# A change to a kernel

A Trainium2 kernel in raw Bass. Each change is traced through the code before it is run; then its result is given, and at the end why.

## The inputs

From the reference program:

~~~python
kernel_name = 'mk_gps_d1_gnn_r8_dc9ed9'
~~~

The reference program's inputs, by name, type and shape:

~~~text
x: float32 [6250, 256]
src: int32 [100000]
dst: int32 [100000]
L0_gnn_W: float32 [256, 256]
L0_gnn_b: float32 [256]
L0_mix_wq: float32 [256, 256]
L0_mix_bq: float32 [256]
L0_mix_wk: float32 [256, 256]
L0_mix_bk: float32 [256]
L0_mix_wv: float32 [256, 256]
L0_mix_bv: float32 [256]
L0_mix_wo: float32 [256, 256]
L0_mix_bo: float32 [256]
L0_ffn_gate_w: float32 [256, 8]
L0_ffn_gate_b: float32 [8]
L0_ffn_w1: float32 [8, 256, 1024]
L0_ffn_b1: float32 [8, 1024]
L0_ffn_w2: float32 [8, 1024, 256]
L0_ffn_b2: float32 [8, 256]
~~~

## The kernel

This version passes the check below. Parts that the changes do not touch are left out, as marked.

~~~python
from contextlib import ExitStack
import concourse.bass as bass
from concourse import mybir
F32 = mybir.dt.float32
F16 = mybir.dt.float16
I32 = mybir.dt.int32
ALU = mybir.AluOpType
ACT = mybir.ActivationFunctionType
AX = mybir.AxisListType.X
P = 128
# ... lines 11 to 16 stand in the diff
N = 6250
NT = -(-N // P)
# ... lines 19 to 21 left out
G = 4
RQ = 7
FIRST = 4
RING = RQ * G
# ... lines 26 to 34 left out
OQ = 4
EARLY = 4
NB = 4
BATCHES = -(-NT // NB)
ESTG = 1024
NX = 8
F = 1024
FC = F // P
CAP = 977
SLOTS = 1024
JOBS = SLOTS // P
LO = 2048.0
ROW = D + 4
C_RSTD, C_NMR, C_PRB, C_TOK = D, D + 1, D + 2, D + 3
RB = 6
RING_X = -(-(RQ - FIRST) * G * D // DX) - 1
LAG = RQ - 2
KB = 4
# ... lines 53 to 59 stand in the diff
PLANNED = J0 + LEAD
JB = 4
FB = 4
PB = 8
GW = D + NX
# ... lines 65 to 68 left out
def gps_block(nc, x, src, dst, gnn_w, gnn_b, wq, bq, wk, bk, wv, bv, wo, bo,
              gate_w, gate_b, w1, b1, w2, b2, out):
    table = nc.dram_tensor("table", [NT * P, 2 * D], F16).ap()
    rows = nc.dram_tensor("rows", [NX * SLOTS + P, ROW], F32).ap()
# ... lines 73 to 76 left out
    with ExitStack() as ctx:
        def sb(name, shape, dt=F32):
            return ctx.enter_context(nc.sbuf_tensor(name, shape, dt))
# ... lines 80 to 83 left out
        w2s = sb("w2s", [P, NX * FC * D])
        tall = w2s[:, 0:NT * D].bitcast(F16).rearrange("p (t d) -> p t d", d=2 * D)
# ... lines 86 to 106 left out
        shared = sb("shared", [P, FIRST * G * D + NT * DX])
        x0 = FIRST * G * D
        gathered = shared[:, 0:RING * D].bitcast(F16).rearrange("p (s d) -> p s d", d=2 * D)
        dif = shared[:, 0:NB * D].rearrange("p (b d) -> p b d", d=D)
        xall = shared[:, x0:x0 + NT * DX].rearrange("p (t d) -> p t d", d=DX)
        at = [RING * D]
        def part_of(n):
            at[0] += n
# ... lines 115 to 121 stand in the diff
        cols = part_of(2 * D)
        st, xjt = cols[:, 0:D], cols[:, D:2 * D]
        hs = part_of(F).rearrange("p (c n) -> p c n", c=FC)
        y = part_of(3 * D).rearrange("p (a d) -> p a d", a=3)
# ... lines 126 to 129 left out
        tb = part_of(D)
        xres = part_of(D)
        set0 = RING * D + DK * GW + D
        gs = shared[:, set0:set0 + DK * DX].rearrange("p (k n) -> p k n", k=DK)
        gt = shared[:, set0 + 600:set0 + 600 + DK * D].rearrange("p (k n) -> p k n", k=DK)
        ksr = shared[:, set0 + 1200:set0 + 1200 + D]
# ... lines 136 to 152 stand in the diff
        gbs = sb("gbs", [P, NX])
        ident = sb("ident", [P, P])
        tri = sb("tri", [P, P])
        c16 = sb("c16", [P, 4, P], F16)
        zero16, ones16, tri16 = c16[:, 0, :], c16[:, 1, :], c16[:, 2, :]
        any16 = c16[:, :, :].rearrange("p a b -> p (a b)")
# ... lines 159 to 176 left out
        onehot = sb("onehot", [P, OQ, G, P], F16)
        sel_f = onehot[:, :, :, :].rearrange("p a b c -> p (a b c)").bitcast(F32)
        tile_iota = sb("tile_iota", [P, P])
        mv = sel_f[:, 0:2 * NT].rearrange("p (t a) -> p t a", a=2)
        rstd = sel_f[:, 2 * NT:3 * NT]
# ... lines 182 to 190 stand in the diff
        row_at = sb("row_at", [P, RB], I32)
        jtok = sb("jtok", [P, FB], I32)
        lg = sb("lg", [P, 5, NX])
# ... lines 194 to 205 left out
        pA = bank("pA")
        pD = bank("pD")
        pT = bank("pT")
        pQ = bank("pQ")
        pH0 = bank("pH0")
# ... lines 211 to 223 stand in the diff
        x_in = [sem(f"x_in{i}") for i in range(BATCHES)]
        block = ctx.enter_context(nc.Block())
# ... lines 226 to 232 left out
            def mark(self, ins):
                ins.then_inc(self.s, 1)
                self.n += 1
            def wait(self):
                self.eng.wait_ge(self.s, self.at + self.n)
        def hold(eng, name):
            eng.sem_inc(S[name], 1)
# ... lines 240 to 257 left out
        def _(sp):
# ... lines 259 to 278 left out
            sp.wait_ge(S["e_copied"], 2)
            sp.dma_start(wks[:, :, 0:D], wk.rearrange("(k p) n -> p k n", p=P)).then_inc(S["w_late"], 16)
            sp.dma_start(wks[:, :, D:GW], gate_w.rearrange("(k p) n -> p k n", p=P)).then_inc(S["w_late"], 16)
            sp.dma_start(wvs, wv.rearrange("(k p) n -> p k n", p=P)).then_inc(S["w_late"], 16)
            sp.dma_start(bks, bk.partition_broadcast(P)).then_inc(S["w_late"], 16)
            tab_v = table.rearrange("(t p) d -> t p d", p=P)
            for i in range(BATCHES):
                t0, n = i * NB, len(batch_tiles(i))
                sp.wait_ge(S["ln_lo"], t0 + n)
                sp.dma_start(tab_v[t0:t0 + n, :, :].rearrange("t p d -> p t d"), tall[:, t0:t0 + n, :]).then_inc(S["tab_st"], 16)
            with nc.allow_non_contiguous_dma(reason="bias columns"):
                sp.dma_start(b1s[:, :], b1.rearrange("e (c p) -> p (e c)", p=P)).then_inc(S["w_more"], 16)
                sp.dma_start(bqs[:, :], bq.rearrange("(k p) -> p k", p=P)).then_inc(S["w_more"], 16)
            sp.dma_start(wqs[:, :, :], wq.rearrange("(k p) n -> p k n", p=P)).then_inc(S["w_more"], 16)
            sp.dma_start(bvs[0:1, :], bv.rearrange("(a n) -> a n", a=1)).then_inc(S["w_more"], 16)
            sp.dma_start(gbs[:, :], gate_b.partition_broadcast(P)).then_inc(S["w_more"], 16)
            sp.wait_ge(S["rows_z"], 2)
            for i in range(1, NX):
# ... lines 297 to 303 stand in the diff
                hold(sp, "sp_hold")
                if last:
                    sp.dma_start(xres[0:LAST, :], x[(NT - 1) * P:N, :]).then_inc(S["xr_in"], 16)
                else:
                    sp.dma_start(xres, x_t[bass.ds(t, 1), :, :].rearrange("t p d -> p (t d)")).then_inc(S["xr_in"], 16)
            def store_x1(t, last=False):
# ... lines 310 to 313 left out
                else:
                    sp.dma_start(out_t[bass.ds(t, 1), :, :].rearrange("t p d -> p (t d)"),
                                 rows_sb[:, bass.ds(t % RB, 1), 0:D].rearrange("p a d -> p (a d)")).then_inc(S["row_st"], 16)
# ... lines 317 to 319 left out
            def load_rows(j, scattered, first=False):
# ... lines 321 to 330 left out
                sp.dma_start(jrow[:, bass.ds(j % JB, 1), :].rearrange("p a d -> p (a d)"),
                             rows_t[bass.ds(tile, 1), :, :].rearrange("t p d -> p (t d)")).then_inc(S["j_in"], 16)
            def load_weights(j, first=False):
                e = load_plan(sp, j, 1)
                for h, (used, name) in enumerate((("h0_ps", "w1a_in"), ("h1_ps", "w1b_in"))):
# ... lines 336 to 338 left out
                    sp.dma_start(w1b[:, h, :, :], w1_v[bass.ds(e * DK, DK), :, h * 512:h * 512 + 512].rearrange("k p f -> p k f")).then_inc(S[name], 16)
            def load_bias(j, first=False):
                e = load_plan(sp, j, 1)
                if not first:
# ... lines 343 to 349 stand in the diff
                    load_rows(t - T0 + 2, t * 16 - 16, rows == "first")
                if not isinstance(t, int) or t + 1 < NT:
                    load_res(t + 1, isinstance(t, int) and t + 1 == NT - 1)
                if weights:
# ... lines 354 to 366 stand in the diff
            for t in range(NT - 2, END):
                step(t)
# ... lines 369 to 378 left out
            sp.wait_ge(S["fin_sc"], end * 16 + 32)
# ... lines 380 to 382 left out
        def _(g):
            g.memset(edges[:, 0:ESTG].bitcast(I32), int(PAD_DST)).then_inc(S["e_padded"], 1)
            g.memset(edges[:, ESTG:2 * ESTG].bitcast(I32), 0).then_inc(S["e_padded"], 1)
            g.memset(xall[:, NT - 1, 0:D], 0.0).then_inc(S["x_pad"], 1)
            g.iota(iota_i, [[1, P]], base=0, channel_multiplier=0).then_inc(S["iota_ok"], 1)
            g.iota(chunk_i[:, :], [[P, EBLK]], base=0, channel_multiplier=1).then_inc(S["iota_ok"], 1)
            g.memset(ident[:, :], 0.0).then_inc(S["consts"], 1)
            g.memset(tri[:, :], 1.0).then_inc(S["consts"], 1)
            g.memset(c16[:, 1:4, :], 1.0).then_inc(S["consts"], 1)
            g.memset(zero16, 0.0).then_inc(S["consts"], 1)
# ... lines 393 to 402 stand in the diff
                            pattern=[[1, P]], channel_multiplier=-1).then_inc(S["ident_ok"], 1)
            g.wait_ge(S["rows_z"], 2)
            g.dma_start(rows_t[0:JOBS, :, :].rearrange("s p d -> p s d"),
                        empty.rearrange("p (a d) -> p a d", a=1).broadcast_to([P, JOBS, ROW])).then_inc(S["scat_done"], 16)
            g.dma_start(rows_t[NX * JOBS, :, :], empty).then_inc(S["fin_sc"], 16)
            for i in range(BATCHES):
                g.wait_ge(S["ln_rs"], i + 1)
                for t in batch_tiles(i)[0:HALF_B]:
                    g.tensor_scalar(xall[:, t, 0:D], xall[:, t, 0:D], mv[:, t, 0:1], rstd[:, t:t + 1],
                                    ALU.subtract, ALU.mult).then_inc(S["ln_xn"], 1)
# ... lines 413 to 423 left out
                g.sem_inc(S["fin_free"], 1)
# ... lines 425 to 457 left out
                g.sem_inc(S["relayed"], 1)
# ... lines 459 to 461 left out
            def gather(i, q, tile=None, tend=None, done_r=None):
                s = q % RQ
                first = isinstance(i, int) and i == 0
# ... lines 465 to 500 left out
            end = g.value_load(last_job, min_val=J0, max_val=J0 + NX * JOBS)
            with g.Fori(NT - T0, end + 1) as j:
# ... lines 503 to 517 stand in the diff
                a.activation(std[:, t0:t0 + n], mv[:, t0:t0 + n, 1], ACT.Sqrt, bias=eps[:, 0:1]).then_inc(S["ln_std"], 1)
            def columns_out(t):
                a.wait_ge(S["xt_ps"], t + 1)
# ... lines 521 to 530 stand in the diff
                if t < NT:
                    high(t)
                    if t % NB == NB - 1 and t // NB + 2 < BATCHES:
                        std_(t // NB + 2)
# ... lines 535 to 538 left out
                if t == 3 * NB:
                    for w, b in enumerate((pH0, pH1)):
                        a.wait_ge(S["gw_wide"], w + 1)
                        a.activation(turned_w[:, w, :, :].rearrange("p k n -> p (k n)"), b[:, :], ACT.Copy).then_inc(S["gw_sb"], 1)
# ... lines 543 to 556 left out
            a.activation(gt[:, :, :].rearrange("p k n -> p (k n)"), pY[:, :], ACT.Copy)
            a.activation(ksr[0:1, :], pX[0:1, 0:D], ACT.Copy).then_inc(S["gt_ok"], 1)
# ... lines 559 to 567 stand in the diff
                a.activation(ss, pA[:, 0:D], ACT.Copy, scale=rdeg[:, 0:1]).then_inc(S["ah_ok"], 1)
            def query(t, den=True):
                if isinstance(t, int) and t == 0:
                    a.wait_ge(S["qd_ps"], 1)
                else:
                    a.wait_ge(S["qf_ok"], t)
                    a.sem_inc(S["act_hold"], 1)
# ... lines 575 to 579 left out
            def divisor(t):
                a.wait_ge(S["qd_ps"], t + 2)
                a.activation(qn, pQ[:, D:2 * D], ACT.Identity, bias=eps[:, 1:2]).then_inc(S["dn_ok"], 1)
            def deviation(t):
                a.wait_ge(S["st_ok"], t + 1)
                a.activation(sd[:, 0:1], sc[:, 1:2], ACT.Sqrt, bias=eps[:, 0:1]).then_inc(S["sd_ok"], 1)
            def softmax(t):
                a.wait_ge(S["nmx_ok"], t + 1)
                a.activation(lg[:, 1, :], lg[:, 0, :], ACT.Exp, bias=sc[:, 4:5], accum_out=sc[:, 5:6]).then_inc(S["ex_ok"], 1)
            def job_rows(j):
                a.wait_ge(S["j_in"], j * 16 + 16)
                a.sem_inc(S["act_hold"], 1)
                a.activation(xj, jrow[:, j % JB, 0:D], ACT.Identity,
                             scale=jrow[:, j % JB, C_RSTD:C_RSTD + 1],
                             bias=jrow[:, j % JB, C_NMR:C_NMR + 1]).then_inc(S["xj_ok"], 1)
            def columns(t, node, job):
                a.wait_ge(S["t_ps"], t + 1)
                lo, hi = 0 if node else D, 2 * D if job else D
                a.activation(cols[:, lo:hi], pT[:, lo:hi], ACT.Copy).then_inc(S["t_sb"], 1)
            def hidden(j):
                e = load_plan(a, j, 1)
                for h, (name, ph) in enumerate((("h0_ps", pH0), ("h1_ps", pH1))):
                    a.wait_ge(S[name], j + 1)
# ... lines 603 to 609 stand in the diff
                    ready(t)
                if inner or t + 1 < NT:
                    query(t + 1)
                if inner or t < NT:
                    divisor(t)
                if turn:
                    job_rows(t - T0 + 1)
                if inner or 1 <= t <= NT:
# ... lines 618 to 626 stand in the diff
                step(t, False, False)
            step(T0 - 1, True, False)
            with a.Fori(T0, NT - 1) as t:
                step(t)
# ... lines 631 to 641 left out
        def _(pe):
            pe.wait_ge(S["ident_ok"], 2)
            def turn_edges(a):
                pe.wait_ge(S["e_f32"], a + 1)
# ... lines 646 to 648 left out
                ins.then_inc(S["e_ps"], 1)
            def turn(t):
# ... lines 651 to 657 left out
            for t in range(NT):
                turn(t)
                if t == NB:
# ... lines 661 to 666 stand in the diff
                                ins = pe.transpose(b[:, i * D + k * P:i * D + (k + 1) * P], w[:, k, i * P:(i + 1) * P], ident[:, :])
                        ins.then_inc(S["gw_wide"], 1)
                if t == 5 * NB:
                    pe.wait_ge(S["gw_sb"], 2)
                    pe.wait_ge(S["gc_in"], 1)
                    for w in range(2):
                        for k in range(DK):
# ... lines 674 to 680 stand in the diff
                    ins.then_inc(S["gc_ps"], 1)
            pe.wait_ge(S["e_bound"], 1)
            for a in range(2):
                ins = pe.transpose(pX[0:NT, a * P:(a + 1) * P], bounds[:, a, :], ident[:, :])
            ins.then_inc(S["e_bt"], 1)
            pe.wait_ge(S["e_lohi"], 1)
# ... lines 687 to 690 left out
            pe.matmul(pX[0:NT, 0:1], new_row[0:1, 0:NT], ident[0:1, 0:1], start=True, stop=True).then_inc(S["e_newps"], 1)
# ... lines 692 to 698 left out
            pe.wait_ge(S["w_late"], 16 * 4)
# ... lines 700 to 706 left out
            def sum_keys(t, b, rows_n=P, last=False):
                pe.wait_ge(S["kk_ok"], t + 1)
                for k in range(DK):
                    ins = pe.matmul(gp[k][:, 0:DX], kr[0:rows_n, b, k * P:(k + 1) * P], xall[0:rows_n, t, :], start=False, stop=last)
# ... lines 711 to 717 stand in the diff
                def load_span(t):
                    return pe.value_load(words[0:1, bass.ds(t, 1)], min_val=1, max_val=EQ * NT * PACK)
                def add(f, final):
                    n = pe.snap(pair_r)
                    pe.wait_ge(S["relayed"], f + 1)
# ... lines 723 to 736 stand in the diff
                    pe.reg_mov(now_r, lo)
                    pe.reg_mov(last_r, lo + w % PACK - 1)
                    at_ = pe.snap(at_r)
                    with pe.If(at_ < lo):
                        with pe.Fori(at_, lo) as f:
                            pe.wait_ge(S["relayed"], f + 1)
# ... lines 743 to 749 stand in the diff
                        add(now, False)
                        pe.reg_add(now_r, now_r, 1)
                        pe.sem_inc(S["pe_hold"], 1)
                def sum_rest():
                    now, last = pe.snap(now_r), pe.snap(last_r)
                    with pe.If(now < last):
                        with pe.Fori(now, last) as f:
                            add(f, False)
                        pe.sem_inc(S["pe_hold"], 1)
# ... lines 759 to 771 left out
                def project_sum(t):
                    pe.wait_ge(S["t_sb"], t + 1)
                    pe.sem_inc(S["pe_hold"], 1)
                    pe.wait_ge(S["qn_ok"], t + 1)
                    if not isinstance(t, int) or t >= 1:
# ... lines 777 to 783 stand in the diff
                    return ins
                def count(t):
# ... lines 786 to 788 left out
                    for c, m in ((GW, tri16), (GW + NX, ones16)):
                        pe.matmul(pX[:, c:c + NX], m, oh16[:, :], start=True, stop=False)
                        ins = pe.matmul(pX[:, c:c + NX], ones16, cnt16[:, :], start=False, stop=True)
# ... lines 792 to 803 stand in the diff
                    for h in range(2):
                        pe.wait_ge(S["w1b_in" if h else "w1a_in"], j * 16 + 16)
                        for c in range(FC // 2):
# ... lines 807 to 810 left out
                def turn_sums(t):
                    pe.wait_ge(S["s_ok"], t + 1)
                    pe.sem_inc(S["pe_hold"], 1)
# ... lines 814 to 816 left out
                def turn_rows(j):
                    pe.wait_ge(S["xj_ok"], j + 1)
                    pe.sem_inc(S["pe_hold"], 1)
# ... lines 820 to 822 left out
                def step(t, turn=True, work=True, out_=True):
                    inner = not isinstance(t, int)
                    if inner or 1 <= t <= NT:
                        ins = project_sum(t - 1)
                    else:
                        pe.wait_ge(S["t_sb"], t)
                    if inner or 2 <= t:
                        ins = count(t - 2)
                    if inner or t >= 1:
                        ins.then_inc(S["px_ps"], 1)
                    if inner or t < NT:
                        pe.wait_ge(S["qf_ok"], t + 1)
                        pe.sem_inc(S["pe_hold"], 1)
                        if inner or t + 1 < NT:
                            query(t + 1)
                        divisor(t).then_inc(S["qd_ps"], 1)
                    if out_:
                        expert(t - T0 - 1)
                    if work:
                        hidden(t - T0)
                    if inner or t < NT:
                        ins = turn_sums(t)
                    if turn:
                        ins = turn_rows(t - T0 + 1)
                    ins.then_inc(S["t_ps"], 1)
                    if inner or t + 1 < NT:
                        sum_start(load_span(t + 1))
                        sum_rest()
# ... lines 851 to 860 left out
                        pe.sem_inc(S["slots"], RQ - FIRST)
# ... lines 862 to 904 left out
                with pe.Fori(0, n - 1) as i:
# ... lines 906 to 908 left out
                    pe.sem_inc(S["pe_hold"], 1)
# ... lines 910 to 914 left out
                pe.sem_inc(S["pe_hold"], 1)
# ... lines 916 to 918 left out
        def _(v):
            c = Chain(v, S["dve_c"])
            v.wait_ge(S["iota_ok"], 2)
# ... lines 922 to 924 left out
            c.mark(v.memset(cnt16[:, :], 0.0))
# ... lines 926 to 932 stand in the diff
            c.mark(v.memset(pst[:, 2, NX:NX + 1], 0.0))
            def edge_values(a):
                v.wait_ge(S[("e_dst", "e_src")[a]], 48)
                v.tensor_copy(edge_f(a).rearrange("p b e -> p (b e)"), edge_f(a).bitcast(I32).rearrange("p b e -> p (b e)")).then_inc(S["e_f32"], 1)
            def edge_limits():
                v.wait_ge(S["e_f32"], 2)
# ... lines 939 to 943 left out
            def edge_columns(a):
                v.wait_ge(S["e_ps"], a + 1)
# ... lines 946 to 948 left out
                v.tensor_copy(t[:, 512:ECP], b1_[:, 0:ECP - 512]).then_inc(S["e_copied"], 1)
# ... lines 950 to 953 left out
            def rest(t):
# ... lines 955 to 981 stand in the diff
                v.wait_ge(x_in[i], 16)
                for j, t in enumerate(batch_tiles(i)):
                    ins = v.bn_stats(stats[:, i % 2, j, :], xall[:, t, 0:D])
                c(ins)
                moments(i)
            for i in range(BATCHES):
# ... lines 988 to 991 left out
                for t in batch_tiles(i)[HALF_B:]:
                    v.tensor_scalar(xall[:, t, 0:D], xall[:, t, 0:D], mv[:, t, 0:1], rstd[:, t:t + 1],
                                    ALU.subtract, ALU.mult).then_inc(S["ln_xv"], 1)
# ... lines 995 to 997 left out
                for j in range(NB):
                    if i + 2 < BATCHES and j < len(batch_tiles(i + 2)):
                        ins = v.bn_stats(stats[:, i % 2, j, :], xall[:, (i + 2) * NB + j, 0:D])
                    if i > 0:
                        rest((i - 1) * NB + j)
                if i + 2 < BATCHES:
                    c(ins)
                    moments(i + 2)
# ... lines 1006 to 1011 stand in the diff
                if i == 3:
# ... lines 1013 to 1038 left out
            v.sem_inc(S["e_bound"], 1)
# ... lines 1040 to 1049 left out
            v.sem_inc(S["e_lohi"], 1)
# ... lines 1051 to 1069 left out
            def keys(t, b):
                v.wait_ge(S["k_ps"], t + 1)
                c.mark(v.scalar_tensor_tensor(xgs[:, t, :], keys_ps(t)[:, D:GW], std[:, t:t + 1], xgs[:, t, :], ALU.mult, ALU.add))
                v.tensor_tensor(kb[:, b, :], keys_ps(t)[:, 0:D], bks, ALU.add).then_inc(S["kb_ok"], 1)
# ... lines 1074 to 1080 stand in the diff
                v.reg_mov(pair_r, 1)
                def one_hot(ch, wait=True):
                    n = v.snap(pair_r)
                    if wait:
                        v.wait_ge(S["oh_slots"], n)
                    v.tensor_tensor(onehot[:, n % OQ, :, :],
                                    tile_iota[:, :].rearrange("p (a n) -> p a n", a=1).broadcast_to([P, G, P]),
                                    dst_t[:, bass.ds(ch % EQ * G, G)].rearrange("p (g a) -> p g a", a=1).broadcast_to([P, G, P]),
                                    ALU.is_equal).then_inc(S["oh_ready"], 1)
# ... lines 1090 to 1102 left out
                        v.sem_inc(S["dve_hold"], 1)
# ... lines 1104 to 1107 left out
                        v.sem_inc(S["dve_hold"], 1)
# ... lines 1109 to 1111 left out
                    v.sem_inc(S["dve_hold"], 1)
                    p = part("tile_c", t)
# ... lines 1114 to 1121 left out
                def shares(t):
# ... lines 1123 to 1128 left out
                    assert k.n == K["share_c"]
                    v.tensor_tensor(qn, qf, qn, ALU.mult).then_inc(S["qn_ok"], 1)
                def degrees(t):
# ... lines 1132 to 1143 stand in the diff
                    v.wait_ge(S["ah_ok"], t + 1)
# ... lines 1145 to 1164 stand in the diff
                    hold(v, "dve_hold")
# ... lines 1166 to 1172 stand in the diff
                    assert k.n == K["x1_c"]
                    hold(v, "dve_hold")
                    v.bn_aggr(sc[:, 0:2], stats[:, 0, 0, :]).then_inc(S["st_ok"], 1)
                def route(t):
# ... lines 1177 to 1185 left out
                    v.tensor_scalar(sc[:, 4:5], sc[:, 3:4], -1.0, None, ALU.mult).then_inc(S["nmx_ok"], 1)
# ... lines 1187 to 1223 left out
                def post(j):
                    k = part("post_c", j)
                    y1, mask, yc = y[:, 0, :], y[:, 1, :].bitcast(I32), y[:, 2, :]
                    same = fin[:, j % FB, :]
                    v.wait_ge(S["y_ps"], j + 1)
                    v.sem_inc(S["dve_hold"], 1)
                    v.wait_ge(S["b2_in"], j * 16 + 16)
                    v.sem_inc(S["dve_hold"], 1)
                    v.tensor_tensor(y1, pY[:, 0:D], b2r, ALU.add).then_inc(S["y_sb"], 1)
                    v.wait_ge(S["y_sb"], j + 1)
                    v.sem_inc(S["dve_hold"], 1)
                    k(v.tensor_scalar(y1, y1, jrow[:, j % JB, C_PRB:C_PRB + 1], None, ALU.mult))
                    v.wait_ge(S["fin_free"], j + 1)
                    v.sem_inc(S["dve_hold"], 1)
# ... lines 1238 to 1245 left out
                    v.tensor_tensor(fin[:, j % FB, :], yc, jrow[:, j % JB, 0:D], ALU.add).then_inc(S["fin_ok"], 1)
                    v.wait_ge(S["fin_ok"], j + 1)
                    v.sem_inc(S["j_free"], 1)
                def step(t, planned=True, job=True):
                    inner = not isinstance(t, int)
                    if inner or t < NT:
                        late()
                        degrees(t)
                    if inner or t + 1 < NT:
                        next_tile(t)
                    if inner or t < NT:
                        combine(t)
                    if inner or 1 <= t <= NT:
                        node_out(t - 1)
                    if inner or t >= 2:
                        place(t - 2)
                    if planned:
                        plan(t - T0 + LEAD, 1.0 if isinstance(t, int) and t == END - 1 else float(P))
                    if inner or t >= 1:
                        v.sem_inc(S["px_free"], 1)
                    if inner or t < NT:
                        shares(t)
                    if inner or t + 1 < NT:
                        queries(t + 1)
                    if inner or t < NT:
                        residual(t)
                    if inner or 1 <= t <= NT:
                        route(t - 1)
                    if job:
                        post(t - T0 - 1)
                v.sem_inc(S["oh_ready"], 1)
# ... lines 1277 to 1279 left out
                for t in range(NT + 2):
                    if t < NT:
# ... lines 1282 to 1288 stand in the diff
                c.mark(v.memset(kvt[:, :, :], 0.0))
                for k in range(DK):
# ... lines 1291 to 1295 left out
                v.wait_ge(S["kvt_ps"], 1)
# ... lines 1297 to 1301 left out
                v.sem_inc(S["kvt_ok"], 1)
                some()
# ... lines 1304 to 1310 stand in the diff
                v.sem_inc(S["j_free"], JB)
                queries(0)
# ... lines 1313 to 1361 left out
~~~

## The check

Each version is built for the chip and then run in the instruction-level simulator with its race detector on. The run must end, and the outputs must be finite and agree with the reference within bounds. A version can fail by a data race, a semaphore race, a deadlock, NaN or inf, wrong values, a read of memory that it has not written, or a refusal by the build. The simulator fills memory that was never written with NaN and refuses most reads of bytes that still belong to an earlier tile. The race detector takes semaphore waits and drains, with what follows from them, as order. Queue order serves between TensorE's matmuls and transposes, except in the row-tile case below; on another engine it does not order a compute instruction's write after an earlier compute instruction's read, whatever the distance. It also counts as data races, when nothing orders them, two engines on one PSUM bank and 32-partition quadrant, reads included; two matmuls from different row tiles of one tiling mode into one bank and quadrant; and two Pool instructions in which different Q7 cores both read or both write the same 16 partitions, the cores being counted from each operand's start partition. A wait on an engine's compute instruction covers its earlier compute instructions. Most reads of SBUF or PSUM bytes last written under another tensor's name are refused, padding included.

## Change 1, to the kernel above

~~~diff
--- before.py
+++ after.py
@@ -11,6 +11,7 @@
 D = 256
 DK = D // P
 DX = D + 1
+DC = D - 1
 HEADS = 8
 HD = D // HEADS
 HB = P // HD
@@ -53,7 +54,7 @@
 HALF_B = NB // 2
 TICKS = [t for t in range(RING_X, NT) if t % 3]
 BEHIND = 2
-T0 = 10
+T0 = 8
 LEAD = 3
 END = NT + BEHIND
 J0 = END - T0
@@ -115,7 +116,7 @@
             assert at[0] <= x0 + NT * DX, at[0] - x0 - NT * DX
             return shared[:, at[0] - n:at[0]]
         ms = part_of(DK * GW).rearrange("p (k n) -> p k n", k=DK)
-        bgb = part_of(D)
+        bob = part_of(D)
         w1b = part_of(DK * F).rearrange("p (h k f) -> p h k f", h=2, k=DK)
         jrow = part_of(JB * ROW).rearrange("p (a d) -> p a d", a=JB)
         xj = part_of(D)
@@ -136,17 +137,15 @@
         kvt = shared[:, set0 + 1500:set0 + 1500 + DK * P].rearrange("p (k n) -> p k n", k=DK)
         early0 = NB * D
         turned_w = shared[:, early0:early0 + 2 * DK * D].rearrange("p (w k n) -> p w k n", w=2, k=DK)
-        wide_b = shared[:, early0 + 2 * DK * D:early0 + 2 * DK * D + 3 * DK * P].rearrange("p (w k n) -> p w k n", w=3, k=DK)
-        bo_f = shared[:, early0 + 1800:early0 + 1800 + D]
+        wide_b = shared[:, early0 + 2 * DK * D:early0 + 2 * DK * D + 2 * DK * P].rearrange("p (w k n) -> p w k n", w=2, k=DK)
+        w_last = shared[:, early0 + 1800:early0 + 1800 + D]
         b1s = sb("b1s", [P, NX * FC])
         wqs = sb("wqs", [P, DK, D])
         wgs = sb("wgs", [P, DK, GW])
         ks = sb("ks", [P, DK, P])
         gws = sb("gws", [P, DK, NX])
-        bo16 = sb("bo16", [33, D], F16)
-        two16 = sb("two16", [33, P], F16)
-        gbias = sb("gbias", [P, 2, DK])
-        gcon = sb("gcon", [P, 3, NX])
+        gbias = sb("gbias", [P, DK])
+        gcon = sb("gcon", [P, 2, NX])
         xgs = sb("xgs", [P, NT, NX])
         std = sb("std", [P, NT])
         bqs = sb("bqs", [P, DK])
@@ -182,9 +181,6 @@
         iota_i = tile_iota[:, :].bitcast(I32)
         stats = sb("stats", [P, 2, NB, 6])
         deg = sb("deg", [P, 2])
-        mask = sb("mask", [P, 1])
-        cnt = sb("cnt", [P, 1])
-        tg = sb("tg", [P, NX])
         rdeg = sb("rdeg", [P, 2])
         rows_sb = sb("rows_sb", [P, RB, ROW])
         empty = rows_sb[:, 0, :]
@@ -211,13 +207,13 @@
         pH1 = bank("pH1")
         pY = bank("pY")
         pX = bank("pX")
-        names = """w_in w_late w_more w_big consts iota_ok ident_ok e_src e_dst e_padded e_f32 e_ps e_copied e_bound e_bt e_lohi
+        names = """w_in wg_ok w_late w_more w_big consts iota_ok ident_ok e_src e_dst e_padded e_f32 e_ps e_copied e_bound e_bt e_lohi
           e_rowps e_row e_newps e_new e_baseps spans_ok idx_ok x_pad zeroed tab_st rows_z ln_stats ln_std ln_rs ln_xn ln_xv
           xt_ps xt_sb ln_hi ln_dif ln_lo gw_wide gw_sb gc_in gc_ps gc_ok k_ps kb_ok ke_ok kk_ok kv_used gs_ok gt_ps gt_ok
-          kvt_ps kvt_ok m_ps ms_ok bg_in slots relayed oh_slots oh_ready agg_done rdeg_ok ah_ok s_ok xr_in tb_ok
+          kvt_ps kvt_ok m_ps ms_ok bo_in slots relayed oh_slots oh_ready agg_done rdeg_ok ah_ok s_ok xr_in tb_ok
           qd_ps qe_ok qf_ok dn_ok qn_ok px_ps px_free t_ps t_sb x1_ok st_ok sd_ok nmx_ok ex_ok oh_ok row_ok row_st
           row_stored row_free scat_done plan_ok tail_ok w1a_in w1b_in b2_in j_in j_free xj_ok h0_ps h1_ps h_sb y_ps y_sb
-          fin_ok fin_sc fin_free dve_c tile_c agg_c share_c x1_c tb_c route_c place_c plan_c post_c sp_hold act_hold dve_hold
+          fin_ok fin_sc fin_free dve_c tile_c agg_c share_c x1_c route_c place_c plan_c post_c sp_hold act_hold dve_hold
           pool_hold pe_hold""".split()
         S = {n: sem(n) for n in names}
         landed = [sem(f"landed{j}") for j in range(RQ)]
@@ -297,7 +293,7 @@
                 sp.dma_start(rows_t[i * JOBS:(i + 1) * JOBS, :, :].rearrange("s p d -> p s d"),
                              empty.rearrange("p (a d) -> p a d", a=1).broadcast_to([P, JOBS, ROW])).then_inc(S["zeroed"], 16)
             sp.wait_ge(S["ms_ok"], 2)
-            sp.dma_start(bgb, gnn_b.partition_broadcast(P)).then_inc(S["bg_in"], 16)
+            sp.dma_start(bob, bo.partition_broadcast(P)).then_inc(S["bo_in"], 16)
             sp.dma_start(xres, x_t[0, :, :]).then_inc(S["xr_in"], 16)
             def load_res(t, last=False):
                 sp.wait_ge(S["tb_ok"], t)
@@ -343,7 +339,10 @@
                     sp.wait_ge(S["y_sb"], j)
                     hold(sp, "sp_hold")
                 sp.dma_start(b2r, b2[bass.ds(e, 1), :].broadcast_to([P, D])).then_inc(S["b2_in"], 16)
-            def step(t, rows=True, weights=True, bias=True):
+            def load_out(e):
+                sp.dma_start(w2s[:, bass.ds(e * FC * D, FC * D)].rearrange("p (c d) -> p c d", c=FC),
+                             w2[bass.ds(e, 1), :, :].rearrange("e (c p) d -> p (e c) d", p=P)).then_inc(S["w_big"], 16)
+            def step(t, rows=True, weights=True, bias=True, big=False):
                 if not isinstance(t, int) or 1 <= t <= NT:
                     store_x1(t - 1, isinstance(t, int) and t == NT)
                 if rows:
@@ -354,13 +353,15 @@
                     load_weights(t - T0 + 1, weights == "first")
                 if bias:
                     load_bias(t - T0, bias == "first")
+                if big:
+                    load_out(t)
                 if not isinstance(t, int) or 1 <= t <= NT:
                     stored(t - 1)
-            step(0, False, False, False)
+            step(0, False, False, False, True)
             with sp.Fori(1, T0 - 2) as t:
-                step(t, False, False, False)
-            step(T0 - 2, "first", False, False)
-            step(T0 - 1, True, "first", False)
+                step(t, False, False, False, True)
+            step(T0 - 2, "first", False, False, True)
+            step(T0 - 1, True, "first", False, True)
             step(T0, True, True, "first")
             with sp.Fori(T0 + 1, NT - 2) as t:
                 step(t)
@@ -393,10 +394,11 @@
             g.memset(eps[:, 0:1], EPS).then_inc(S["consts"], 1)
             g.memset(eps[:, 1:2], 1e-6).then_inc(S["consts"], 1)
             g.memset(xall[:, :, D:DX], 1.0).then_inc(S["consts"], 1)
-            g.memset(two16[:, :], 0.0).then_inc(S["consts"], 1)
+            g.memset(tall[:, :, DC:D], 1.0).then_inc(S["consts"], 1)
+            g.memset(tall[:, :, D + DC:2 * D], 0.0).then_inc(S["consts"], 1)
             g.memset(empty[:, 0:C_TOK], 0.0).then_inc(S["rows_z"], 1)
             g.memset(empty[:, C_TOK:ROW].bitcast(I32), N).then_inc(S["rows_z"], 1)
-            g.wait_ge(S["consts"], 8)
+            g.wait_ge(S["consts"], 9)
             g.affine_select(out=ident[:, :], in_=ident[:, :], compare_op=ALU.not_equal, fill=1.0, base=0,
                             pattern=[[-1, P]], channel_multiplier=1).then_inc(S["ident_ok"], 1)
             g.affine_select(out=tri[:, :], in_=tri[:, :], compare_op=ALU.is_ge, fill=0.0, base=0,
@@ -503,15 +505,15 @@
                 finish(j)
         @block.scalar
         def _(a):
-            a.dma_start(wgs[:, :, 0:D], gnn_w.rearrange("(k p) n -> p k n", p=P)).then_inc(S["w_in"], 16)
+            a.dma_start(wgs[:, 0, 0:D], gnn_w[0:P, :]).then_inc(S["w_in"], 16)
+            a.dma_start(wgs[0:P - 1, 1, 0:D], gnn_w[P:DC, :]).then_inc(S["w_in"], 16)
+            a.dma_start(wgs[P - 1:P, 1, 0:D], gnn_b.rearrange("(a n) -> a n", a=1)).then_inc(S["w_in"], 16)
+            a.dma_start(w_last, gnn_w[DC:D, :].broadcast_to([P, D])).then_inc(S["w_in"], 16)
             a.dma_start(wos[:, :, 0:D], wo.rearrange("(k p) n -> p k n", p=P)).then_inc(S["w_in"], 16)
             a.dma_start(gws[:, :, :], gate_w.rearrange("(k p) n -> p k n", p=P)).then_inc(S["w_in"], 16)
             with nc.allow_non_contiguous_dma(reason="bias columns"):
-                a.dma_start(gbias[:, 0, :], bo.rearrange("(k p) -> p k", p=P)).then_inc(S["w_in"], 16)
-                a.dma_start(gbias[:, 1, :], gnn_b.rearrange("(k p) -> p k", p=P)).then_inc(S["w_in"], 16)
-            for r in (0, 32):
-                a.dma_start(bo_f[r:r + 1, :], bo.rearrange("(a n) -> a n", a=1)).then_inc(S["w_in"], 16)
-            a.wait_ge(S["consts"], 8)
+                a.dma_start(gbias[:, :], bo.rearrange("(k p) -> p k", p=P)).then_inc(S["w_in"], 16)
+            a.wait_ge(S["consts"], 9)
             def std_(i):
                 t0, n = i * NB, len(batch_tiles(i))
                 a.wait_ge(S["ln_stats"], i + 1)
@@ -521,10 +523,10 @@
                 a.activation(xts[:, t, :, :].rearrange("p k n -> p (k n)"), turned(t), ACT.Copy).then_inc(S["xt_sb"], 1)
             def high(t):
                 normed(a, t)
-                a.activation(tall[:, t, 0:D], xall[:, t, 0:D], ACT.Copy).then_inc(S["ln_hi"], 1)
+                a.activation(tall[:, t, 0:DC], xall[:, t, 0:DC], ACT.Copy).then_inc(S["ln_hi"], 1)
             def low(t):
                 a.wait_ge(S["ln_dif"], t + 1)
-                a.activation(tall[:, t, D:2 * D], dif[:, t % NB, :], ACT.Copy, scale=LO).then_inc(S["ln_lo"], 1)
+                a.activation(tall[:, t, D:D + DC], dif[:, t % NB, 0:DC], ACT.Copy, scale=LO).then_inc(S["ln_lo"], 1)
             std_(0)
             std_(1)
             for t in range(NT + 2):
@@ -559,9 +561,6 @@
             a.wait_ge(S["m_ps"], 1)
             for k in range(DK):
                 a.activation(ms[:, k, :], (pQ, pT)[k][:, 0:GW], ACT.Copy).then_inc(S["ms_ok"], 1)
-            for e in range(NX):
-                a.dma_start(w2s[:, e * FC * D:(e + 1) * FC * D].rearrange("p (c d) -> p c d", c=FC),
-                            w2[e, :, :].rearrange("(c p) d -> p c d", p=P)).then_inc(S["w_big"], 16)
             def ready(t):
                 a.wait_ge(S["rdeg_ok"], t + 1)
                 a.sem_inc(S["act_hold"], 1)
@@ -603,7 +602,7 @@
                     for c in range(FC // 2):
                         ins = a.activation(hs[:, h * FC // 2 + c, :], ph[:, c * P:(c + 1) * P], ACT.Relu,
                                            bias=b1s[:, bass.ds(e * FC + h * FC // 2 + c, 1)])
-                ins.then_inc(S["h_sb"], 1)
+                    ins.then_inc(S["h_sb"], 1)
             def step(t, turn=True, work=True):
                 inner = not isinstance(t, int)
                 if inner or t < NT:
@@ -618,9 +617,9 @@
                     deviation(t - 1)
                 if work:
                     hidden(t - T0)
+                columns(t, inner or t < NT, turn)
                 if inner or 1 <= t <= NT:
                     softmax(t - 1)
-                columns(t, inner or t < NT, turn)
             query(0)
             step(0, False, False)
             with a.Fori(1, T0 - 1) as t:
@@ -661,6 +660,7 @@
                     turn_edges(1)
                 if t == 2 * NB:
                     pe.wait_ge(S["w_in"], 16 * 7)
+                    pe.wait_ge(S["wg_ok"], 1)
                     for w, b in ((wgs, pH0), (wos, pH1)):
                         for k in range(DK):
                             for i in range(DK):
@@ -674,7 +674,7 @@
                             for i in range(DK):
                                 pe.matmul(pH0[:, (w * DK + k) * NX:(w * DK + k + 1) * NX], turned_w[:, w, i, k * P:(k + 1) * P], gws[:, i, :],
                                           start=(i == 0), stop=(i == DK - 1))
-                    for w in range(3):
+                    for w in range(2):
                         for k in range(DK):
                             ins = pe.matmul(pH0[:, (4 + w) * NX:(5 + w) * NX], wide_b[:, w, k, :], gws[:, k, :],
                                             start=(k == 0), stop=(k == DK - 1))
@@ -711,7 +711,7 @@
                 ins.then_inc(S["kv_used"], 1)
             pe.sem_inc(S["kv_used"], KB)
             pe.sem_inc(S["slots"], FIRST)
-            pe.sem_inc(S["oh_slots"], OQ)
+            pe.sem_inc(S["oh_slots"], OQ - 1)
             with pe.register("held") as at_r, pe.register("pair") as pair_r, pe.register("now") as now_r, pe.register("last") as last_r:
                 pe.reg_mov(at_r, 0)
                 pe.reg_mov(pair_r, 1)
@@ -723,14 +723,12 @@
                     pe.sem_inc(S["pe_hold"], 1)
                     pe.wait_ge(S["oh_ready"], n + 1)
                     for j in range(G):
-                        stop = final and j == G - 1
-                        m = pe.matmul(pA[:, :], onehot[:, n % OQ, j, :], gathered[:, (f % RQ) * G + j, :], start=False, stop=stop)
-                        if j == G - 1 and not final:
-                            m.then_inc(S["slots"], 1)
-                    m = pe.matmul(pD[:, :], ones16, onehot[:, n % OQ, :, :].rearrange("p g n -> p (g n)"), start=False, stop=False)
-                    m.then_inc(S["oh_slots"], 1)
-                    if final:
-                        pe.matmul(pD[:, 0:1], zero16, any16[:, 0:1], start=False, stop=True).then_inc(S["agg_done"], 1)
+                        m = pe.matmul(pA[:, :], onehot[:, n % OQ, j, :], gathered[:, (f % RQ) * G + j, :], start=False,
+                                      stop=final and j == G - 1)
+                        if j == 0:
+                            m.then_inc(S["oh_slots"], 1)
+                        if j == G - 1:
+                            m.then_inc(S["agg_done" if final else "slots"], 1)
                     pe.reg_add(pair_r, pair_r, 1)
                 def sum_start(w):
                     lo = pe.snap(w // PACK)
@@ -743,7 +741,6 @@
                             pe.sem_inc(S["slots"], 1)
                         pe.sem_inc(S["pe_hold"], 1)
                     pe.matmul(pA[:, :], zero16, any16, start=True, stop=False)
-                    pe.matmul(pD[:, :], zero16, any16, start=True, stop=False)
                 def sum_some():
                     now, last = pe.snap(now_r), pe.snap(last_r)
                     with pe.If(now < last):
@@ -777,7 +774,6 @@
                         pe.sem_inc(S["pe_hold"], 1)
                         pe.wait_ge(S["px_free"], t)
                     pe.matmul(pX[:, 0:GW], st[:, 0:P], wgs[:, 0, :], start=True, stop=False)
-                    pe.matmul(pX[:, 0:D], two16[:, :], bo16[:, :], start=False, stop=False)
                     pe.matmul(pX[:, 0:GW], st[:, P:D], wgs[:, 1, :], start=False, stop=False)
                     for m in range(DK):
                         ins = pe.matmul(pX[:, 0:GW], qn[:, m * P:(m + 1) * P], ms[:, m, :], start=False, stop=(m == DK - 1))
@@ -792,12 +788,13 @@
                     return ins
                 def expert(j):
                     e = load_plan(pe, j, 1)
-                    pe.wait_ge(S["h_sb"], j + 1)
-                    pe.sem_inc(S["pe_hold"], 1)
                     if not isinstance(j, int) or j >= 1:
                         pe.wait_ge(S["y_sb"], j)
                         pe.sem_inc(S["pe_hold"], 1)
                     for c in range(FC):
+                        if c % (FC // 2) == 0:
+                            pe.wait_ge(S["h_sb"], j * 2 + (1 if c == 0 else 2))
+                            pe.sem_inc(S["pe_hold"], 1)
                         ins = pe.matmul(pY[:, 0:D], hs[:, c, :], w2s[:, bass.ds(e * FC * D + c * D, D)], start=(c == 0), stop=(c == FC - 1))
                     ins.then_inc(S["y_ps"], 1)
                 def hidden(j):
@@ -926,7 +923,6 @@
             v.wait_ge(S["ident_ok"], 2)
             c.mark(v.tensor_copy(tri16, tri[:, :]))
             c.mark(v.memset(ks[:, :, :], 0.0))
-            c.mark(v.memset(bo16[:, :], 0.0))
             c.mark(v.memset(spans[:, :, :], 1 << 30))
             c.mark(v.memset(pend[:, :], float(P)))
             c.mark(v.memset(pst[:, 0, :], 0.0))
@@ -955,27 +951,24 @@
                 if t >= NB:
                     v.wait_ge(S["ln_lo"], t - NB + 1)
                 v.wait_ge(S["ln_hi"], t + 1)
-                v.tensor_tensor(dif[:, t % NB, :], xall[:, t, 0:D], tall[:, t, 0:D], ALU.subtract).then_inc(S["ln_dif"], 1)
+                v.tensor_tensor(dif[:, t % NB, 0:DC], xall[:, t, 0:DC], tall[:, t, 0:DC], ALU.subtract).then_inc(S["ln_dif"], 1)
             def gate_columns():
                 c.mark(v.memset(new_row[:, :], 0.0))
-                v.wait_ge(S["w_in"], 16 * 7)
                 c.mark(v.memset(wide_b[:, 0, :, :], 1.0))
-                c.mark(v.memset(two16[0:1, :], 1.0))
-                c.mark(v.memset(two16[32:33, :], 1.0 / LO))
-                for w in range(2):
-                    for k in range(DK):
-                        c.mark(v.tensor_copy(wide_b[:, 1 + w, k, :], gbias[:, w, k:k + 1].broadcast_to([P, P])))
+                for k in range(DK):
+                    c.mark(v.tensor_copy(wide_b[:, 1, k, :], gbias[:, k:k + 1].broadcast_to([P, P])))
                 c.wait()
                 v.sem_inc(S["gc_in"], 1)
-                c.mark(v.tensor_copy(bo16[0:1, :], bo_f[0:1, :]))
-                c(v.tensor_copy(bo16[32:33, :], bo_f[32:33, :]))
-                c(v.tensor_tensor(bo_f[32:33, :], bo_f[32:33, :], bo16[32:33, :], ALU.subtract))
-                c(v.tensor_scalar(bo16[32:33, :], bo_f[32:33, :], LO, None, ALU.mult))
+            def last_row():
+                v.wait_ge(S["w_in"], 16 * 7)
+                c.mark(v.tensor_tensor(wgs[:, 0, 0:D], wgs[:, 0, 0:D], w_last, ALU.subtract))
+                c(v.tensor_tensor(wgs[0:P - 1, 1, 0:D], wgs[0:P - 1, 1, 0:D], w_last[0:P - 1, :], ALU.subtract))
+                v.sem_inc(S["wg_ok"], 1)
             def gate_sums():
                 v.wait_ge(S["gc_ps"], 1)
                 c.mark(v.tensor_copy(wgs[:, :, D:GW], pH0[:, 0:DK * NX].rearrange("p (k n) -> p k n", k=DK)))
                 c.mark(v.tensor_copy(wos[:, :, D:GW], pH0[:, DK * NX:2 * DK * NX].rearrange("p (k n) -> p k n", k=DK)))
-                c(v.tensor_copy(gcon[:, :, :], pH0[:, 4 * NX:7 * NX].rearrange("p (w n) -> p w n", w=3)))
+                c(v.tensor_copy(gcon[:, :, :], pH0[:, 4 * NX:6 * NX].rearrange("p (w n) -> p w n", w=2)))
                 v.sem_inc(S["gc_ok"], 1)
             edge_values(0)
             for i in range(2):
@@ -1006,6 +999,7 @@
                 if i == 0:
                     edge_values(1)
                 if i == 1:
+                    last_row()
                     edge_limits()
                 if i == 2:
                     gate_columns()
@@ -1074,7 +1068,7 @@
             def features(t, b):
                 v.wait_ge(S["ke_ok"], t + 1)
                 v.scalar_tensor_tensor(kr[:, b, :], kb[:, b, :], 1.0, kr[:, b, :], ALU.min, ALU.add).then_inc(S["kk_ok"], 1)
-            K = {"agg_c": 4, "share_c": 1, "x1_c": 2, "tb_c": 1, "route_c": 8, "place_c": 10, "tile_c": 1, "plan_c": 8, "post_c": 6}
+            K = {"agg_c": 2, "share_c": 1, "x1_c": 2, "route_c": 8, "place_c": 10, "tile_c": 1, "plan_c": 8, "post_c": 6}
             def part(name, t):
                 return Chain(v, S[name], t * K[name])
             with v.register("pair_v") as pair_r, v.register("first") as first_r, v.register("early_end") as mid_r, v.register("end") as end_r:
@@ -1132,12 +1126,8 @@
                     k = part("agg_c", t)
                     v.wait_ge(S["agg_done"], t + 1)
                     hold(v, "dve_hold")
-                    counts = pD[:, :].rearrange("p (g n) -> p g n", g=G)
-                    k(v.tensor_tensor_reduce(out=counts, in0=counts, in1=ident[:, :].rearrange("p (a n) -> p a n", a=1).broadcast_to([P, G, P]),
-                                             scale=1.0, scalar=0.0, op0=ALU.mult, op1=ALU.add, accum_out=cnt[:, 0:1]))
-                    k.mark(v.tensor_scalar(mask[:, :], cnt[:, 0:1], 1.0, None, ALU.min))
-                    k.mark(v.tensor_scalar(deg[:, 0:1], cnt[:, 0:1], 1.0, None, ALU.max))
-                    k(v.tensor_scalar(deg[:, 1:2], cnt[:, 0:1], 1.0, LO, ALU.max, ALU.mult))
+                    k.mark(v.tensor_scalar(deg[:, 0:1], pA[:, DC:D], 1.0, None, ALU.max))
+                    k(v.tensor_scalar(deg[:, 1:2], pA[:, DC:D], 1.0, LO, ALU.max, ALU.mult))
                     assert k.n == K["agg_c"]
                     v.reciprocal(rdeg[:, :], deg[:, :]).then_inc(S["rdeg_ok"], 1)
                 def combine(t):
@@ -1145,20 +1135,13 @@
                     hold(v, "dve_hold")
                     v.scalar_tensor_tensor(ss, pA[:, D:2 * D], rdeg[:, 1:2], ss, ALU.mult, ALU.add).then_inc(S["s_ok"], 1)
                 def residual(t):
-                    k = part("tb_c", t)
-                    v.wait_ge(S["rdeg_ok"], t + 1)
-                    hold(v, "dve_hold")
                     v.wait_ge(S["xr_in"], t * 16 + 16)
                     hold(v, "dve_hold")
-                    k.mark(v.scalar_tensor_tensor(tg[:, :], gcon[:, 2, :], mask[:, 0:1], xgs[:, t, :], ALU.mult, ALU.add))
-                    assert k.n == K["tb_c"]
-                    v.scalar_tensor_tensor(tb, bgb, mask[:, 0:1], xres, ALU.mult, ALU.add).then_inc(S["tb_ok"], 1)
+                    v.tensor_tensor(tb, bob, xres, ALU.add).then_inc(S["tb_ok"], 1)
                 def node_out(t):
                     k = part("x1_c", t)
                     v.wait_ge(S["tb_ok"], t + 1)
                     hold(v, "dve_hold")
-                    v.wait_ge(S["tb_c"], t + 1)
-                    hold(v, "dve_hold")
                     v.wait_ge(S["row_stored"], t + 1)
                     hold(v, "dve_hold")
                     v.wait_ge(S["row_free"], t + 1)
@@ -1166,7 +1149,7 @@
                     v.wait_ge(S["px_ps"], t + 1)
                     hold(v, "dve_hold")
                     v.tensor_tensor(rows_sb[:, t % RB, 0:D], pX[:, 0:D], tb, ALU.add).then_inc(S["x1_ok"], 1)
-                    k.mark(v.tensor_tensor(lg[:, 4, :], pX[:, D:GW], tg[:, :], ALU.add))
+                    k.mark(v.tensor_tensor(lg[:, 4, :], pX[:, D:GW], xgs[:, t, :], ALU.add))
                     v.wait_ge(S["x1_ok"], t + 1)
                     hold(v, "dve_hold")
                     k(v.bn_stats(stats[:, 0, 0, :], rows_sb[:, t % RB, 0:D]))
@@ -1282,7 +1265,7 @@
                         keys(t, t % KB)
                     if t >= 2:
                         features(t - 2, (t - 2) % KB)
-                        if t - 2 in TICKS:
+                        if t - 2 in TICKS[1:]:
                             some()
                 c.wait()
                 v.wait_ge(S["gs_ok"], 1)
@@ -1304,7 +1287,7 @@
                 v.wait_ge(S["ms_ok"], 2)
                 v.wait_ge(S["zeroed"], 16 * (NX - 1))
                 v.wait_ge(S["scat_done"], 16)
-                v.wait_ge(S["bg_in"], 16)
+                v.wait_ge(S["bo_in"], 16)
                 v.sem_inc(S["row_stored"], RB)
                 v.sem_inc(S["row_free"], RB - 1)
                 v.sem_inc(S["fin_free"], FB - 1)
~~~

### Trace

1. Inventory, in diff order.
 - `DC = 255`. `T0` goes 10→8, so END=51, J0=43, PLANNED=46.
 - `bgb` becomes `bob`. `wide_b` shrinks to two blocks and `w_last` takes `bo_f`'s bytes. `bo16`, `two16`, `mask`, `cnt`, `tg` go; `gbias` and `gcon` shrink.
 - Semaphores: `wg_ok` is new, `bg_in` becomes `bo_in`, `tb_c` goes.
 - SP: `load_out` takes the w2 loads from ACT.
 - Pool: two `tall` memsets, `consts` to 9.
 - ACT: weight DMAs, `high`/`low` on 255 columns, `h_sb` per half, `columns` before `softmax`.
 - PE: `wg_ok` wait, `oh_slots` start 3 and its increment at j==0, `agg_done` on pA, pD counting removed, bias matmul removed, `expert` waits split.
 - DVE: `last_row`, degree from pA column 255, `residual`, `node_out`, `TICKS[1:]`.

2. Algebra. Normalised rows sum to zero, so x255 equals minus the sum of the other 255. Subtracting `w_last` from rows 0..254 of gnn_w keeps the product. Column 255 of the high half is 1.0 and of the low half 0, so pA[:,255] is the edge count. After scaling by 1/max(count,1), it is 1 or 0, which multiplies the gnn_b row at partition 127, k=1. That was the old mask. The gate columns are built from the same `wgs`, so gnn_b's gate share arrives with the mask as well. `bo` reaches x1 through `tb = bob + xres`; its old matmul covered only 0:D, so the gate share of bo came from elsewhere and is untouched. Rounding of the sum-zero identity is near 1e-5 times a weight. Values hold.

3. Who writes the new `tall` columns before the table store? Pool memsets columns 255 and 511; ACT waits `consts` ≥ 9. The marks are ident, tri, c16, zero16, two eps, xall and two tall: nine. ACT then signals `ln_lo`, which SP waits for before storing. ACT writes 0:255 and 256:511, with no shared byte. `dif` is written and read on 0:255 only.

4. `last_row`: `w_in` receives three wgs pieces, w_last, wos, gws and gbias, 7×16, matching the wait of 112. Both subtractions start at partition 0 in all operands. `c(...)` waits for both marks, then `wg_ok` rises. PE waits for it at t=8 before transposing wgs. Could DVE at i=1 need PE past t=8? It needs `ln_rs`/`ln_std` of early batches and `rest(0..3)`, hence `ln_hi` 4; ACT reaches these after PE's first turns. No cycle. `gate_columns` lost its `w_in` wait, yet it runs at i=2, after the wait in `last_row` on the same engine. `w_last` spans early0+1800..2056, and wide_b now ends at early0+1536: disjoint. Later gathers into those bytes follow the table store, which needs later `ln_dif`.

5. One-hot ring. Pairs start at 1; `one_hot` waits `oh_slots` ≥ n. With 3 at the start and one count per first matmul, pair n needs pair n-3's first matmul complete. PE matmuls complete in program order, as the Trainium skill's TensorE page states, so pair n-4 has finished with slot n%4. For n=5: pair 2 has begun and pair 1 is done. No write-after-read race.

6. Does the ring stall DVE? If four one-hots precede the loop without a wait, the first `some()` is n=5 and needs two PE pairs instead of one. `TICKS[1:]` starts it at the second tick, where PE has done two: the old slack exactly. The later `some()` after `kvt_ok` had n one higher and four initial counts; it now has n one lower and three, the same requirement. If the initial four did wait, the fourth would block. The callers using `wait=False` are left out (1090-1111, 1277-1279). The printed `wait=True` parameter shows an unwaited form exists, and after `agg_done` it needs no wait.

7. `add`: final gives `agg_done` on j=3, otherwise `slots`; j==0 and j==3 differ, so one increment each. The old final also gave no `slots`. `agg_done` covers all matmuls into pA.

8. `degrees`: two marks, K["agg_c"]=2, then the wait, then the reciprocal. ACT reads pA only after `rdeg_ok`; DVE's `combine` follows `ah_ok`; PE restarts pA after `s_ok`, through `turn_sums`. There is no bank overlap. `deg` is rewritten only after the next `agg_done`, which follows that chain.

9. `residual` drops `rdeg_ok` and `tb_c`, needed only for mask and tg. `tb` is overwritten after `node_out(t-1)` waited `x1_ok`, so the earlier read is ordered. `bob` is covered by `bo_in` ≥ 16. `lg[:,4]` is marked and waited for through x1_c=2.

10. `h_sb`: ACT adds 2 per job; PE waits 2j+1 before c=0 and 2j+2 before c=4. Job 0: 1 and 2; job 3: 7 and 8. `hidden(j+1)` comes after `expert(j)` on PE in the step, so pH0 and pH1 were read. `hs` rewriting waits for `h0_ps`, behind `expert` in PE order.

11. ACT's `columns(t)` before `softmax(t-1)`: `t_ps` t+1 needs `s_ok`, `xj_ok`, `qf_ok`, `h_sb` and `y_sb`, all supplied before DVE's `place(t-1)` waits for `ex_ok`. No cycle. `cols` was last read by PE before that `t_ps`.

12. w2 loads: steps 0, 1..5, 6 and 7 give experts 0..7 once each. SP waited `ms_ok` ≥ 2, which follows ACT's m_ps wait and so is at least the old order against `tall`. SP step 7 depends on x1 of tile 6 and tb of tile 7, while the first expert is at t=9. The PE wait on `w_big` is left out; one set before PE step 0 would deadlock, but nothing printed places it there.

13. T0: job j is planned at step j+5 and loaded at j+6, waiting 16(j+5) scatter counts: 16 initial plus tiles 0..j+3, exactly those placed. Independent of T0. Fewer full tiles are ready early; the tail runs to a runtime `last_job`.

14. Weighing: no printed line fails. The riskiest new access is the one-hot rewrite under the earlier `oh_slots`, closed by `if j == 0: m.then_inc(S["oh_slots"], 1)` with `OQ - 1`. Deadlock over the unprinted `w_big` wait or one-hot callers is the remaining risk. The forecast is a pass.

Verdict before the run: it passes the check (chance of passing: 72 in 100).

### Result

The version passed the check. It also gave the right result on a Trainium2 chip.

## Why change 1 passed

A near version deadlocked:

~~~text
DeadlockException: Deadlock detected!
simulate(): machine quiescent with 31 timeline(s) still parked — deadlock:
  Core 0: DVE waits for PE, PE waits for DVE.
  The program has branches, so an instruction said to be still to come may never run.
  Core 0: DVE is stuck at I-14188 (FusedRegOps, just before kernel.py:1080): oh_slots (Sem158) is 4 and must be >= 5. PE I-4856 (Matmult, kernel.py:726) would add 1, but comes 13 instructions after I-4815, where PE is stuck; 43 more instructions would add to it.
  Core 0: PE is stuck at I-4815 (Matmult, kernel.py:7
~~~

From that version to this one:

~~~diff
--- before.py
+++ after.py
@@ -1266,5 +1266,5 @@
                     if t >= 2:
                         features(t - 2, (t - 2) % KB)
-                        if t - 2 in TICKS:
+                        if t - 2 in TICKS[1:]:
                             some()
                 c.wait()
~~~

The easiest place to break was the one-hot ring. The change starts `oh_slots` at `OQ - 1` = 3 and moves its increment to each pair's first matmul, `if j == 0: m.then_inc(S["oh_slots"], 1)`. The code's wait, `v.wait_ge(S["oh_slots"], n)`, therefore makes pair n wait for pair n-3's first matmul to complete; before, with 4, it waited for pair n-4 to end. TensorE matmuls complete in program order, as the Trainium skill states, so pair n-4 has left slot `n % OQ` and the rewrite is safe.

The price is one pair of slack. The near version kept `if t - 2 in TICKS:`. Its message shows DVE at "oh_slots (Sem158) is 4 and must be >= 5": 3 + 1, pair 5 waiting for pair 2's first matmul. That Matmult comes 13 instructions after the one where PE is stuck, waiting for DVE. The message is cut there; likely PE waits in `sum_keys` for `kk_ok`, which `features` gives only after DVE leaves `some()`.

If four one-hots precede the loop, as step 6 supposes, `TICKS[1:]` moves pair 5 to the second tick, where the old code made pair 6, which also needed pair 2. The lag again matches the passing kernel's, whose initial `OQ` counts and first tick went together.

The trace in hindsight. The forecast was right. Step 6 decided it: "needs two PE pairs instead of one", with `TICKS[1:]` restoring the old slack; the near run's 4 against 5 confirms the count. Step 5 rightly closed the rewrite race: 3 + (n-3) = n.



Step 6 rested on left-out callers for the first four one-hots and on PE's unprinted ticks; step 12 rested on the unprinted `w_big` wait. The pass settles that neither deadlocks. The near run shows DVE past pair 4, but not whether that pair was made without a wait. The rounding estimate in step 2 was a guess; the passing check and the right result on the chip show only that the values are close enough.

To carry over. When a ring's credit is moved from a pair's last matmul to the next pair's first and the initial credit drops by one, recount which consumer step each producer wait now needs, especially in a prologue where the two engines also wait on each other, and shift the producer's schedule by the lost step.
